# A change to a kernel

A Trainium2 kernel in Tile. Each change is traced through the code before it is run; then its result is given, and at the end why.

## The inputs

The reference program's inputs, by name, type and shape:

~~~text
x: float32 [8, 256, 256]
ctx_768: float32 [8, 256, 192]
L0_attn_W_qkvb: float32 [256, 3088]
L0_attn_W_o: float32 [1024, 256]
L0_attn_ln_g: float32 [256]
L0_attn_ln_b: float32 [256]
L0_xattn_Wq: float32 [256, 1024]
L0_xattn_Wk: float32 [192, 1024]
L0_xattn_Wv: float32 [192, 1024]
L0_xattn_Wout: float32 [1024, 256]
L0_xattn_bout: float32 [256]
L0_ffn_router_w: float32 [256, 8]
L0_ffn_w1: float32 [8, 256, 1024]
L0_ffn_w2: float32 [8, 1024, 256]
~~~

## The kernel

This version passes the check below. Parts that the changes do not touch are left out, as marked.

~~~python
from contextlib import ExitStack
import concourse.bass as bass
import concourse.tile as tile
from concourse import mybir
from concourse.masks import make_identity
from concourse._compat import with_exitstack
F32 = mybir.dt.float32
F32R = mybir.dt.float32r
I32 = mybir.dt.int32
AF = mybir.ActivationFunctionType
ALU = mybir.AluOpType
AX = mybir.AxisListType
PSUM = bass.MemoryType.PSUM
DRAM = bass.MemoryType.DRAM
P = 128
EPS = 1e-5
D_BUFS = 3
KV_AT = 9
MIX_AT = 1.5
FIN_AT = 1.5
EXPAND = 2
T_LAG = 3
A_LAG = 4
O_LAG = 6
P_BUFS = 3
PE_EVERY = 1000
@with_exitstack
def decoder_layer(
    ctx: ExitStack,
    tc: tile.TileContext,
    x: bass.AP,
    ctx_768: bass.AP,
    w_qkvb: bass.AP,
    w_o: bass.AP,
    ln_g: bass.AP,
# ... lines 36 to 45 left out
):
    nc = tc.nc
    T, S, D = x.shape
    GR = S // P
    GT = T * P
    NT = T * S
    DC = D // P
    H, HD = 16, 64
    HE = w_qkvb.shape[1] // H
    HH = H // 4
    HW = HH * HD
    XH, XD = 8, 128
    CC = 96
    E, _, F = w1.shape
    FC = F // P
    CAP = NT // E
    G = NT // P
    NJ = NT // P
    J = P // T
    NI = P // J
    const = ctx.enter_context(tc.tile_pool(name="const", bufs=1))
    ident = const.tile([P, P], F32, name="ident")
    make_identity(nc, ident)
    minus = const.tile([P, P], F32R, name="minus")
    nc.vector.tensor_scalar(minus, ident, -1.0, None, ALU.mult)
    eps = const.tile([P, 1], F32, name="eps")
    nc.gpsimd.memset(eps, EPS)
    same = const.tile([P, J], F32, name="same")
    nc.gpsimd.memset(same, 0.0)
    for k in range(T):
        nc.gpsimd.affine_select(
            out=same, in_=same, compare_op=ALU.not_equal, fill=1.0,
            base=-J * k, pattern=[[-1, J]], channel_multiplier=1,
        )
    dram = ctx.enter_context(tc.tile_pool(name="dram", bufs=1, space=DRAM))
    RW = 2 * D + 2
    slots = dram.tile([E * CAP, RW], F32, name="slots")
    qd = dram.tile([XH, P, 2, NT], F32, name="qd")
    kd = dram.tile([XH, P, 2, 2, 4, 256], F32, name="kd")
    vd = dram.tile([XH, NJ, 2, P, XD], F32, name="vd")
    md = dram.tile([4 * GR, T, P, HH * T], F32, name="md")
    res = ctx.enter_context(tc.tile_pool(name="res", bufs=1))
    xr = res.tile([P, G, D], F32, name="xr")
    small = ctx.enter_context(tc.tile_pool(name="small", bufs=4))
    rw = res.tile([P, DC, E], F32, name="rw")
    mv3 = res.tile([P, G, 2], F32, name="mv3")
    scores = res.tile([P, G, E], F32, name="scores")
    token = res.tile([P, G], I32, name="token")
    nc.gpsimd.iota(token, pattern=[[P, G]], base=0, channel_multiplier=1)
    spare = res.tile([P, G], F32, name="spare")
    nc.vector.tensor_scalar(spare, token, float(E * CAP), None, ALU.add)
    enum_i = res.tile([P, G, E], I32, name="enum_i")
    nc.gpsimd.iota(enum_i, pattern=[[0, G], [1, E]], base=-E, channel_multiplier=0)
    enum = res.tile([P, G, E], F32, name="enum")
    nc.vector.tensor_copy(enum, enum_i)
    before = const.tile([P, 2, P], F32, name="before")
    nc.gpsimd.memset(before, 1.0)
    nc.gpsimd.affine_select(
        out=before[:, 0, :], in_=before[:, 0, :], compare_op=ALU.is_gt, fill=0.0,
        base=0, pattern=[[1, P]], channel_multiplier=-1,
    )
    def statistics(src, n):
        mv = small.tile([P, n, 2], F32, tag="mv", name="mv")
        for i in range(n):
            st = small.tile([P, 6], F32, tag="st", name="st")
            nc.vector.bn_stats(st, src[:, i, :])
            nc.vector.bn_aggr(mv[:, i, :], st)
        inverse_root(mv)
        return mv
    def inverse_root(mv):
        n = mv.shape[1]
        sd = small.tile([P, n], F32, tag="sd", name="sd")
        nc.scalar.activation(sd, mv[:, :, 1], AF.Sqrt, bias=eps)
        nc.vector.reciprocal(mv[:, :, 1], sd)
    def normalise(dst, src, mv, i):
        nc.vector.tensor_scalar(dst, src, mv[:, i, 0:1], mv[:, i, 1:2], ALU.subtract, ALU.mult)
    def split(hi, lo, src, scale=None):
        if scale is None:
            nc.scalar.copy(hi, src)
            nc.vector.tensor_tensor(lo, src, hi, ALU.subtract)
        else:
            nc.scalar.mul(hi, src, scale)
            nc.vector.scalar_tensor_tensor(lo, src, scale, hi, ALU.mult, ALU.subtract)
    def split_product(hi, lo, ps):
        nc.scalar.copy(hi, ps)
        nc.tensor.matmul(ps, minus, hi, start=False, stop=True, skip_group_check=True)
        nc.scalar.copy(lo, ps)
    def product(dst, lhs, rhs, start=True, stop=True):
        n = len(lhs)
        for i, ((ah, al), (bh, bl)) in enumerate(zip(lhs, rhs)):
            nc.tensor.matmul(dst, ah, bh, start=(start and i == 0), stop=False)
            nc.tensor.matmul(dst, ah, bl, start=False, stop=False)
            nc.tensor.matmul(dst, al, bh, start=False, stop=(stop and i == n - 1))
    with ExitStack() as l1:
        b1 = l1.enter_context(tc.tile_pool(name="b1", bufs=1))
        ps_m = l1.enter_context(tc.tile_pool(name="ps_m", bufs=2, space=PSUM))
        ps_t = l1.enter_context(tc.tile_pool(name="ps_t", bufs=1, space=PSUM))
        ps_f = l1.enter_context(tc.tile_pool(name="ps_f", bufs=3, space=PSUM))
        ps_k = l1.enter_context(tc.tile_pool(name="ps_k", bufs=2, space=PSUM))
        for t in range(T):
            (nc.sync, nc.scalar)[t % 2].dma_start(xr[:, t, :], x[t, 0:P, :])
        w_h = w_qkvb.rearrange("(c p) (h e) -> p c h e", p=P, e=HE)
        def load_weights(hh, kinds):
            parts = []
            for name, off, queues in kinds:
                hi = b1.tile([P, DC, HW], F32R, tag=f"w{name}h", name=f"w{name}h")
                lo = b1.tile([P, DC, HW], F32R, tag=f"w{name}l", name=f"w{name}l")
                ws = b1.tile([P, DC, HH, HD], F32, tag=f"ws{name}", name=f"ws{name}")
                for c in range(DC):
                    queues[c].dma_start(ws[:, c], w_h[:, c, hh * HH : (hh + 1) * HH, off : off + HD])
                split(hi, lo, ws.rearrange("p c h d -> p c (h d)"))
                parts.append((hi, lo))
            return parts
        both = (nc.sync, nc.scalar)
        KQ = (("k", HD, both), ("q", 0, both))
        V = (("v", 2 * HD, (nc.sync, nc.sync)),)
        wb_s = b1.tile([P, DC, H], F32, name="wb_s")
        for c in range(DC):
            nc.gpsimd.dma_start(wb_s[:, c, :], w_h[:, c, :, 3 * HD])
        wb = b1.tile([P, DC, 2, H], F32R, name="wb")
        split(wb[:, :, 0, :], wb[:, :, 1, :], wb_s)
        def transposed(dst_h, dst_l, src):
            tp = ps_t.tile([P, 4, P], F32, tag="tp", name="tp")
            for c in range(DC):
                nc.tensor.transpose(tp[:, c, :], src[:, c * P : (c + 1) * P], ident)
            split(dst_h, dst_l, tp[:, 0:DC, :])
        norms = {}
        def first_norm(g):
            mv = b1.tile([P, T, 2], F32, tag="mv1", name="mv1", bufs=2)
            for t in range(T):
                st = small.tile([P, 6], F32, tag="st", name="st")
                nc.vector.bn_stats(st, xr[:, g * T + t, :])
                nc.vector.bn_aggr(mv[:, t, :], st)
            inverse_root(mv)
            hTh = b1.tile([P, DC, GT], F32R, tag="hTh", name="hTh", bufs=2)
            hTl = b1.tile([P, DC, GT], F32R, tag="hTl", name="hTl", bufs=2)
            beta = b1.tile([P, T, H], F32, tag="beta", name="beta", bufs=2)
            norms[g] = (mv, hTh, hTl, beta)
            yield 0.1
            for t in range(T):
                hs = b1.tile([P, D], F32, tag="h", name="h", bufs=2)
                normalise(hs, xr[:, g * T + t, :], mv, t)
                tok = slice(t * P, (t + 1) * P)
                transposed(hTh[:, :, tok], hTl[:, :, tok], hs)
                yield 0.25
            for t in range(T):
                tok = slice(t * P, (t + 1) * P)
                bp = ps_f.tile([P, 512], F32, tag="f", name="bp")
                for c in range(DC):
                    nc.tensor.matmul(
                        bp[:, 0 : 2 * H], hTh[:, c, tok], wb[:, c].rearrange("p a h -> p (a h)"),
                        start=(c == 0), stop=False,
                    )
                for c in range(DC):
                    nc.tensor.matmul(bp[:, 0:H], hTl[:, c, tok], wb[:, c, 0, :], start=False, stop=(c == DC - 1))
                nc.vector.tensor_reduce(
                    beta[:, T - 1 - t, :], bp[:, 0 : 2 * H].rearrange("p (a h) -> p h a", a=2), AX.X, ALU.add
                )
                yield 0.45
            nc.vector.tensor_scalar(beta, beta, -1.0, 87.0, ALU.mult, ALU.min)
            nc.scalar.activation(beta, beta, AF.Exp)
            nc.vector.tensor_scalar(beta, beta, 1.0, None, ALU.add)
            nc.vector.reciprocal(beta, beta)
            yield 0.1
        def keys_values():
            with ExitStack() as kv:
                kp = kv.enter_context(tc.tile_pool(name="kv", bufs=1))
                ctx_rows = ctx_768.rearrange("b s c -> (b s) c").rearrange("(j p) c -> p j c", p=P)
                W4 = 4 * XD
                NH = NJ // 2
                def weights(w, name, hq):
                    hi = kp.tile([CC, 2, W4], F32R, tag=f"{name}h", name=f"{name}h")
                    lo = kp.tile([CC, 2, W4], F32R, tag=f"{name}l", name=f"{name}l")
                    for c in range(2):
                        ws = kp.tile([CC, W4], F32, tag="wst", name="wst")
                        nc.sync.dma_start(ws, w[c * CC : (c + 1) * CC, hq * W4 : (hq + 1) * W4])
                        split(hi[:, c, :], lo[:, c, :], ws)
                    return hi, lo
                for half in range(2):
                    cT = [kp.tile([CC, 2, NH * P], F32R, tag=f"cT{lev}", name=f"cT{lev}") for lev in "hl"]
                    for j in range(0, NH, 4):
                        cs = kp.tile([P, 4, 2 * CC], F32, tag="cs", name="cs")
                        j0 = half * NH + j
                        nc.sync.dma_start(cs, ctx_rows[:, j0 : j0 + 4, :])
                        for c in range(2):
                            tp = ps_k.tile([P, 4, P], F32, tag="f", name="tp")
# ... lines 232 to 240 left out
                    for hq in range(XH // 4):
                        wkh, wkl = weights(wk, "wk", hq)
                        wvh, wvl = weights(wv, "wv", hq)
                        for a in range(4):
                            cols = slice(a * XD, (a + 1) * XD)
                            for b in range(2):
# ... lines 247 to 250 left out
                                ps = ps_k.tile([P, 512], F32, tag="f", name="ps")
# ... lines 252 to 254 left out
                                ev = kp.tile([P, 2, 512], F32R, tag="ev", name="ev", bufs=2)
# ... lines 256 to 261 left out
                        for j in range(NH):
                            keys = slice(j * P, (j + 1) * P)
                            ps = ps_k.tile([P, 512], F32, tag="f", name="ps")
# ... lines 265 to 268 left out
                            ev = kp.tile([P, 2, 512], F32R, tag="ev", name="ev", bufs=2)
# ... lines 270 to 276 left out
        def make_steps(c, t, st):
# ... lines 278 to 280 left out
            qt = b1.tile([P, 2, HW], F32, tag="qt", name="qt", bufs=2)
            for dst, (wh, wl), row, first in ((kt, st["w"][0], 2 * T - 2 - t, 1), (qt, st["w"][1], t, 0)):
                ps = ps_m.tile([P, 2, HW], F32, tag="mm", name="mm")
# ... lines 284 to 289 left out
                e = b1.tile([P, 2, HW], F32, tag="e", name="e", bufs=2)
# ... lines 291 to 297 left out
        def dots(t, st):
            for r in (t, t + 1):
                for row, n, other in (
                    (2 * T - 1 - r, r, st["k"][:, T - 1 - r, :]), (r, r + 1, st["q"][:, r - t, :])
                ):
                    for s in range(0, n, 4):
                        m = min(4, n - s)
                        steps = slice(T - s - m, T - s)
                        prod = b1.tile([P, 4, HW], F32, tag="prod", name="prod", bufs=3)
# ... lines 307 to 314 left out
        def solve(c, st):
# ... lines 316 to 319 left out
            w = b1.tile([P, T, HH], F32, tag="w", name="w")
# ... lines 321 to 326 left out
            xs = b1.tile([P, 2 * T, T, HH], F32, tag="xs", name="xs")
            nc.vector.memset(xs, 0.0)
            nc.vector.memset(xs.rearrange("p a b h -> p (a b) h")[:, T * T : 2 * T * T : T + 1, :], 1.0)
            tmp = b1.tile([P, 9 * 4 * HH], F32, tag="tmp", name="tmp")
# ... lines 331 to 340 left out
            mo = b1.tile([P, T, HH, T], F32, tag="mo", name="mo")
            nc.vector.tensor_copy(mo, xs[:, 0:T, ::-1, :].rearrange("p t r h -> p r h t"))
            nc.sync.dma_start(md[c].rearrange("r p x -> p r x"), mo.rearrange("p r h t -> p r (h t)"))
            mc = b1.tile([P, NI, HH * T], F32, tag="mc", name="mc", bufs=2)
# ... lines 345 to 349 left out
        def mix(c, st, ap):
# ... lines 351 to 353 left out
            A = HW // P
            wo = ap.tile([P, A, D], F32, tag="wo", name="wo")
            nc.sync.dma_start(wo, w_o.rearrange("(c p) d -> p c d", p=P)[:, hh * A : (hh + 1) * A, :])
            loT = ap.tile([P, A, GT], F32, tag="loT", name="loT")
            loT_v = loT.rearrange("p a (x i) -> p a x i", i=NI)
            for i in range(0, NI, 2):
                ps = ps_f.tile([P, 2, HW], F32, tag="f", name="ps")
# ... lines 361 to 365 left out
                v = ap.tile([P, 2, HW], F32, tag="v", name="v", bufs=2)
                nc.scalar.copy(v, ps)
                mx = ap.tile([P, 2, HH, P], F32, tag="mx", name="mx", bufs=1)
# ... lines 369 to 376 left out
                op = ps_f.tile([P, 2, A, P], F32, tag="f", name="op")
# ... lines 378 to 388 left out
            if first:
                sums[g] = ap.tile([P, T, D], F32, tag="hs", name="hs")
            for t in range(0, T, 2):
                ps = ps_f.tile([P, 2, D], F32, tag="f", name="ps")
# ... lines 393 to 402 left out
        def finish(g, ap):
            rows = ap.tile([P, 3, D], F32, tag="rows", name="rows")
# ... lines 405 to 418 left out
            hTh = b1.tile([P, DC, GT], F32R, tag="hTh", name="h2Th", bufs=2)
            hTl = b1.tile([P, DC, GT], F32R, tag="hTl", name="h2Tl", bufs=2)
            for t in range(T):
                h2 = b1.tile([P, D], F32, tag="h", name="h2", bufs=2)
# ... lines 423 to 429 left out
            for h in range(XH):
                ws = ap.tile([P, DC, XD], F32, tag="wqs", name="wqs")
                nc.sync.dma_start(ws, wq_v[:, :, h * XD : (h + 1) * XD])
                wh = ap.tile([P, DC, XD], F32R, tag="wqh", name="wqh")
                wl = ap.tile([P, DC, XD], F32R, tag="wql", name="wql")
                split(wh, wl, ws, 1.5 * XD ** -0.5)
                for b in range(GT // 512):
                    cols = slice(b * 512, (b + 1) * 512)
                    ps = ps_k.tile([P, 512], F32, tag="f", name="ps")
# ... lines 439 to 442 left out
                    ev = ap.tile([P, 2, 512], F32R, tag="qv", name="qv", bufs=2)
                    split_product(ev[:, 0, :], ev[:, 1, :], ps)
                    q0 = g * GT + b * 512
                    nc.sync.dma_start(qd[h, :, :, q0 : q0 + 512], ev.bitcast(F32))
                    yield 1.35
        def run(gen):
            for _ in gen:
                pass
        def at(priority, gen):
            here = tc.cur_priority
            tc.cur_priority = priority
            run(gen)
            tc.cur_priority = here
        run(first_norm(0))
        for t in range(T):
            (nc.sync, nc.scalar)[t % 2].dma_start(xr[:, T + t, :], x[t, P : 2 * P, :])
        empty = b1.tile([P, RW], F32, tag="prod", name="empty", bufs=3)
        nc.gpsimd.memset(empty, 0.0)
        nc.gpsimd.memset(empty[:, RW - 1 :].bitcast(I32), NT)
        nc.sync.dma_start(
            slots.rearrange("(p a) w -> p a w", p=P), empty.unsqueeze(1).to_broadcast([P, E * CAP // P, RW])
        )
        nc.sync.dma_start(rw, router_w.rearrange("(c p) e -> p c e", p=P))
        base = tc.cur_priority
        CH = 1000
        ap = l1.enter_context(tc.tile_pool(name="ap", bufs=1))
        at(base + int(KV_AT * CH), keys_values())
        for c in range(len(chunks)):
            tc.cur_priority = base + c * CH
            st = {"w": load_weights(chunks[c][1], KQ) if c == 0 or chunks[c][1] != chunks[c - 1][1] else st["w"]}
            st["k"] = b1.tile([P, T, HW], F32, tag="k", name="k", bufs=2)
            st["z"] = b1.tile([P, 2 * T, HH], F32, tag="z", name="z", bufs=2)
            st["c"] = b1.tile([P, 2 * T, T, HH], F32, tag="cg", name="cg", bufs=2)
            nc.gpsimd.memset(st["c"], 0.0)
            for t in range(0, T, 2):
                make_steps(c, t, st)
# ... lines 479 to 486 left out
    with ExitStack() as l2:
        p2 = l2.enter_context(tc.tile_pool(name="l2", bufs=2))
        ps_s = l2.enter_context(tc.tile_pool(name="ps_s", bufs=3, space=PSUM))
        ps_a = l2.enter_context(tc.tile_pool(name="ps_a", bufs=2, space=PSUM))
        NB = 4
        NQ = 2 * P
        wout_v = wout.rearrange("(h p) d -> p h d", p=P)
        blocks = [(g, h, b) for g in range(GR) for h in range(XH) for b in range(T // 2)]
        NBL = len(blocks)
# ... lines 496 to 498 left out
        def load_keys(g, h):
            ks = []
            for b in range(NB):
                k = p2.tile([P, 2, 512], F32R, tag="k", name="k", bufs=5)
                nc.scalar.dma_start(
                    k.rearrange("p l (f x) -> p l f x", f=2).bitcast(F32), kd[h, :, :, :, b, :]
                )
                ks.append(k)
            heads[(g, h)] = [ks, None, None]
        def load_values(g, h):
            vs = []
            for c in range(NB):
                v = p2.tile([P, 4, 2, XD], F32R, tag="v", name="v", bufs=5)
                nc.scalar.dma_start(
                    v.bitcast(F32), vd[h, 4 * c : 4 * c + 4].rearrange("a l p d -> p a l d")
                )
                vs.append(v)
            ws = p2.tile([P, D], F32, tag="wos", name="wos", bufs=1)
            nc.scalar.dma_start(ws, wout_v[:, h, :])
            wh = p2.tile([P, D], F32R, tag="woh", name="woh", bufs=1)
            wl = p2.tile([P, D], F32R, tag="wol", name="wol", bufs=1)
            nc.gpsimd.tensor_copy(wh, ws)
            nc.gpsimd.tensor_tensor(wl, ws, wh, ALU.subtract)
            heads[(g, h)][1:] = [vs, (wh, wl)]
        def load_queries(g, h, b):
            q = p2.tile([P, 2, 2 * NQ], F32R, tag="q", name="q", bufs=2)
            q0 = g * GT + b * NQ
            nc.scalar.dma_start(q.bitcast(F32), qd[h, :, :, q0 : q0 + 2 * NQ])
            for o in range(2):
                queries[(g, h, b + o)] = q[:, :, o * NQ : (o + 1) * NQ]
        rows = {}
        def logits(u, i):
            blk, o = divmod(u, 2)
            g, h, b = blocks[blk]
            if i == 0:
                rows[u] = ([], small.tile([P, 2], F32, tag="mx", name="mx"))
# ... lines 535 to 537 left out
            if i % 2 == 0:
                sp.append(ps_s.tile([P, 1024], F32, tag="s", name="s"))
# ... lines 540 to 543 left out
        def greatest(u, half):
            sp, mx = rows[u]
            nc.vector.tensor_reduce(mx[:, half : half + 1], sp[half], AX.X, ALU.max)
            if half == 1:
                nm = small.tile([P, 1], F32, tag="nm", name="nm")
                nc.vector.tensor_scalar(nm, mx[:, 0:1], mx[:, 1:2], -1.0, ALU.max, ALU.mult)
                rows[u] = (sp, nm, small.tile([P, 2], F32, tag="sm", name="sm"))
        weights = {}
        def softmax(u, half):
            sp, nm, sm = rows[u]
            blk, o = divmod(u, 2)
            if blk not in weights:
                weights[blk] = p2.tile([P, 2, 2048], F32, tag="pe", name="pe", bufs=P_BUFS)
            pe = weights[blk][:, o, :]
            if on_pe[blk]:
                dst = pe.rearrange("p (j b k) -> p b j k", b=NB, k=32)[:, 2 * half : 2 * half + 2]
                src = sp[half].rearrange("p (b j k) -> p b j k", b=2, k=32)
            else:
                dst, src = pe[:, half * 1024 : (half + 1) * 1024], sp[half]
            nc.scalar.activation(dst, src, AF.Exp, bias=nm, accum_out=sm[:, half : half + 1])
        scales = {}
        def row_sums(u):
            sm = rows.pop(u)[2]
            rs = small.tile([P, 1], F32, tag="rs", name="rs", bufs=16)
            nc.vector.tensor_reduce(rs, sm, AX.X, ALU.add)
            nc.vector.reciprocal(rs, rs)
            scales[u] = rs
        spread = {}
        def shuffle(blk):
            if on_pe[blk]:
                return
            pe = weights.pop(blk).rearrange("p o (b x) -> p o b x", b=NB)
            d = p2.tile([P, 2, NB, 512], F32, tag="d", name="d", bufs=D_BUFS)
            for a in range(NB):
                for b in range(NB):
                    nc.sync.dma_start(d[b * 32 : (b + 1) * 32, :, a, :], pe[a * 32 : (a + 1) * 32, :, b, :])
            spread[blk] = d
        turned = {}
        def turn(blk, c):
            hi = p2.tile([P, 2, NQ], F32R, tag="pTh", name="pTh", bufs=6)
            lo = p2.tile([P, 2, NQ], F32R, tag="pTl", name="pTl", bufs=6)
            if on_pe[blk]:
                pe = weights[blk]
                tp = ps_s.tile([P, 2, NQ], F32, tag="s", name="tp")
# ... lines 588 to 595 left out
            else:
                d = spread[blk].rearrange("p o a (j k) -> p j (o a) k", k=32)
                f = p2.tile([P, 2, NQ], F32, tag="pT", name="pT", bufs=3)
# ... lines 599 to 607 left out
        def attend(blk, c):
            g, h, _ = blocks[blk]
            v = heads[(g, h)][1][c // 2]
            if c == 0:
                att[blk] = ps_a.tile([P, 2, NQ], F32, tag="ap", name="ap")
            hi, lo = turned.pop((blk, c))
            a0 = c % 2 * 2
            product(
                att[blk][:, 0, :], [(v[:, a0 + a, 0, :], v[:, a0 + a, 1, :]) for a in range(2)],
                [(hi[:, a, :], lo[:, a, :]) for a in range(2)], start=(c == 0), stop=(c == 7),
            )
        outs = {}
        def outputs(blk):
            oT = p2.tile([P, 2, NQ], F32R, tag="oT", name="oT")
            split(oT[:, 0, :], oT[:, 1, :], att[blk][:, 0, :])
            outs[blk] = oT
        def project(blk):
            g, h, _ = blocks[blk]
            oT = outs.pop(blk)
            yp = att[blk]
            for o in range(2):
                cols = slice(o * P, (o + 1) * P)
                product(yp[:, o, :], [(oT[:, 0, cols], oT[:, 1, cols])], [heads[(g, h)][2]])
        def add_up(blk):
            g, h, b = blocks[blk]
            yp = att.pop(blk)
            for o in range(2):
                xt = xr[:, g * T + 2 * b + o, :]
                nc.vector.scalar_tensor_tensor(xt, yp[:, o, :], scales.pop(2 * blk + o), xt, ALU.mult, ALU.add)
        def tile_of(n):
            return n % GR * T + n // GR
        def route(tiles):
            lo, hi = tiles[0], tiles[-1] + 1
            for i in tiles:
                st = small.tile([P, 6], F32, tag="st", name="st")
                nc.vector.bn_stats(st, xr[:, i, :])
                nc.vector.bn_aggr(mv3[:, i, :], st)
            inverse_root(mv3[:, lo:hi, :])
            for i in tiles:
                h3 = p2.tile([P, D], F32, tag="h3", name="h3", bufs=2)
                normalise(h3, xr[:, i, :], mv3, i)
                tp = ps_s.tile([P, 1024], F32, tag="s", name="tp")
                for c in range(DC):
                    nc.tensor.transpose(tp[:, c * P : (c + 1) * P], h3[:, c * P : (c + 1) * P], ident)
                hT = p2.tile([P, DC, P], F32, tag="h3T", name="h3T", bufs=1)
                nc.scalar.copy(hT, tp[:, 0 : DC * P].rearrange("p (c t) -> p c t", c=DC))
                for c in range(DC):
                    nc.tensor.matmul(tp[:, 512 : 512 + E], hT[:, c, :], rw[:, c, :], start=(c == 0), stop=(c == DC - 1))
                nc.vector.tensor_copy(scores[:, i % T * GR + i // T, :], tp[:, 512 : 512 + E])
        counted = []
        scatters = []
        def dispatch(n0, n1):
            n = n1 - n0
            per = slice(n0, n1)
            def wide(a):
                return a.unsqueeze(2).to_broadcast([P, n, E])
            def new(name, *shape):
                return p2.tile([P, *shape], F32, tag=name, name=name, bufs=1)
            pr = new("pr", n, E)
            t1 = new("t1", n)
            sc = scores[:, per, :]
            nc.vector.tensor_reduce(t1, sc, AX.X, ALU.max)
            nc.vector.tensor_tensor(pr, sc, wide(t1), ALU.subtract)
            nc.scalar.activation(pr, pr, AF.Exp)
            nc.vector.tensor_reduce(t1, pr, AX.X, ALU.add)
            nc.vector.reciprocal(t1, t1)
            nc.vector.tensor_tensor(pr, pr, wide(t1), ALU.mult)
            gate = new("gate", n)
            nc.vector.tensor_reduce(gate, pr, AX.X, ALU.max)
            nc.vector.tensor_tensor(pr, pr, wide(gate), ALU.is_equal)
            nc.vector.tensor_tensor(pr, pr, enum[:, per, :], ALU.mult)
            first = new("first", n)
            nc.vector.tensor_reduce(first, pr, AX.X, ALU.min)
            oh = new("oh", n, E)
            nc.vector.tensor_tensor(oh, enum[:, per, :], wide(first), ALU.is_equal)
            up = [new(f"up{i}", n + 1, E) for i in range(2)]
            if counted:
                nc.vector.tensor_copy(up[0][:, 0, :], counted[0])
            else:
                nc.vector.memset(up[0][:, 0, :], 0.0)
            nc.vector.tensor_copy(up[0][:, 1:, :], oh)
            d = 1
            while d <= n:
                nc.vector.tensor_copy(up[1][:, 0:d, :], up[0][:, 0:d, :])
                nc.vector.tensor_tensor(up[1][:, d:, :], up[0][:, d:, :], up[0][:, : n + 1 - d, :], ALU.add)
                up = up[::-1]
                d *= 2
            if n1 < G:
                last = new("last", E)
                nc.vector.tensor_copy(last, up[0][:, n, :])
                counted.append(last)
            cnt = ps_s.tile([P, 1024], F32, tag="s", name="cnt")[:, 0 : n * E].rearrange("p (n e) -> p n e", e=E)
            nc.tensor.matmul(cnt, before[:, 0, :], oh, start=True, stop=False)
            nc.tensor.matmul(cnt, before[:, 1, :], up[0][:, 0:n, :], start=False, stop=True)
            nc.vector.tensor_tensor(pr, cnt, oh, ALU.mult)
            at = new("at", n)
            nc.vector.tensor_reduce(at, pr, AX.X, ALU.add)
            over = new("over", n)
            nc.vector.tensor_scalar(over, at, float(CAP), None, ALU.is_ge)
            nc.vector.tensor_scalar(first, first, float(CAP), float(E * CAP), ALU.mult, ALU.add)
            nc.vector.tensor_tensor(at, at, first, ALU.add)
            nc.vector.tensor_tensor(t1, spare[:, per], at, ALU.subtract)
            nc.vector.tensor_tensor(t1, t1, over, ALU.mult)
            nc.vector.tensor_tensor(at, at, t1, ALU.add)
            put = p2.tile([P, n], I32, tag="put", name="put", bufs=1)
            nc.vector.tensor_copy(put, at)
            for k in range(0, n, 7):
                m = min(7, n - k)
                row = p2.tile([P, m, RW], F32, tag="pe", name="row", bufs=P_BUFS)
                for o in range(m):
                    i = tile_of(n0 + k + o)
                    normalise(row[:, o, 0:D], xr[:, i, :], mv3, i)
                    nc.scalar.copy(row[:, o, D : 2 * D], xr[:, i, :])
                nc.vector.tensor_copy(row[:, :, RW - 2], gate[:, k : k + m])
                nc.vector.tensor_copy(row[:, :, RW - 1].bitcast(I32), token[:, n0 + k : n0 + k + m])
                for o in range(m):
                    scatters.append(nc.gpsimd.indirect_dma_start(
                        out=slots,
                        out_offset=bass.IndirectOffsetOnAxis(ap=put[:, k + o : k + o + 1], axis=0),
                        in_=row[:, o, :],
                        in_offset=None,
                        bounds_check=E * CAP - 1,
                        oob_is_err=False,
                    ))
        seq = list(range(NBL))
        for i in range(1, NBL):
            if on_pe[i]:
                seq[i - 1], seq[i] = seq[i], seq[i - 1]
        N = 2 * NBL
# ... lines 737 to 739 left out
        def stage(u, lag):
            i, o = divmod(u - lag, 2)
            return (seq[i], o) if 0 <= i < NBL else (None, o)
        for u in range(N + O_LAG + 1):
            tb, to = stage(u, T_LAG)
            ab, ao = stage(u, A_LAG)
            ob, oo = stage(u, O_LAG)
            for i in range(4):
                if u < N:
                    logits(u, i)
                if tb is not None:
                    turn(tb, 4 * to + i)
                if u < N and i % 2 == 1:
                    greatest(u, i // 2)
                if 1 <= u <= N and i % 2 == 0:
                    softmax(u - 1, i // 2)
                if ab is not None:
                    attend(ab, 4 * ao + i)
            if 1 <= u <= N:
                row_sums(u - 1)
            if u >= 2 and u % 2 == 0 and u // 2 - 1 < NBL:
                shuffle(u // 2 - 1)
            if ob is not None and oo == 0:
                outputs(ob)
                project(ob)
                add_up(ob)
                g, h, b = blocks[ob]
                if h == XH - 1 and g == 0 and b == T // 2 - 1:
                    route(range(0, T))
                if h == XH - 1 and g == 1 and b == T // 2 - 2:
                    route(range(T, 2 * T - 2))
                if h == XH - 1 and g == 1 and b == T // 2 - 1:
                    route(range(2 * T - 2, 2 * T))
            nb = (u + 1) // 2
            if u % 2 == 1 and nb < NBL:
                if blocks[nb] not in queries:
                    load_queries(*blocks[nb])
                if blocks[nb][0:2] not in heads:
                    load_keys(*blocks[nb][0:2])
            i = (u - A_LAG) // 2 + 1
            if 0 <= i < NBL and heads[blocks[seq[i]][0:2]][1] is None:
                load_values(*blocks[seq[i]][0:2])
        dispatch(0, G - 4)
        dispatch(G - 4, G)
        for g in range(GR):
            nc.sync.dma_start(
                out[:, g * P : (g + 1) * P, :].rearrange("t p d -> p t d"), xr[:, g * T : (g + 1) * T, :]
            )
    with ExitStack() as l3:
        wp = l3.enter_context(tc.tile_pool(name="l3w", bufs=2))
        p3 = l3.enter_context(tc.tile_pool(name="l3", bufs=2))
        ps_t = l3.enter_context(tc.tile_pool(name="ps_t3", bufs=2, space=PSUM))
        ps_h = l3.enter_context(tc.tile_pool(name="ps_h", bufs=2, space=PSUM))
        ps_o = l3.enter_context(tc.tile_pool(name="ps_o", bufs=2, space=PSUM))
        def load_expert(e):
            a = wp.tile([P, DC, F], F32, tag="w1", name="w1_s")
            nc.sync.dma_start(a, w1[e].rearrange("(c p) f -> p c f", p=P))
            b = wp.tile([P, FC, D], F32, tag="w2", name="w2_s")
            nc.sync.dma_start(b, w2[e].rearrange("(c p) d -> p c d", p=P))
            return a, b
        def split_expert(a, b):
            ah = wp.tile([P, DC, F], F32R, tag="w1h", name="w1h")
            al = wp.tile([P, DC, F], F32R, tag="w1l", name="w1l")
            bh = wp.tile([P, FC, D], F32R, tag="w2h", name="w2h")
            bl = wp.tile([P, FC, D], F32R, tag="w2l", name="w2l")
            for hi, lo, src in ((ah, al, a), (bh, bl, b)):
                nc.vector.tensor_copy(hi, src)
                nc.gpsimd.tensor_tensor(lo, src, hi, ALU.subtract)
            return ah, al, bh, bl
        raw = load_expert(0)
        ready = [split_expert(*raw)]
        raw = load_expert(1)
        CT = CAP // P
        for e in range(E):
            w1h, w1l, w2h, w2l = ready.pop(0)
            if e + 1 < E:
                ready.append(split_expert(*raw))
            if e + 2 < E:
                raw = load_expert(e + 2)
            xe = p3.tile([P, CT, RW], F32, tag="xe", name="xe")
            nc.scalar.dma_start(xe, slots[e * CAP : (e + 1) * CAP, :].rearrange("(a p) w -> p a w", p=P))
            tp = ps_t.tile([P, DC, CT, P], F32, tag="tp", name="tp")
            for c in range(DC):
                for a in range(CT):
                    nc.tensor.transpose(tp[:, c, a, :], xe[:, a, c * P : (c + 1) * P], ident)
            xT = [p3.tile([P, DC, CAP], F32R, tag=f"xT{lev}", name=f"xT{lev}") for lev in "hl"]
            split(xT[0], xT[1], tp.rearrange("p c a t -> p c (a t)"))
            ge = []
            for f in range(0, FC, 2):
                hp = ps_h.tile([P, 2, CAP], F32, tag="hp", name="hp")
# ... lines 830 to 835 left out
                gs = p3.tile([P, 2, CAP], F32, tag="gs", name="gs", bufs=4)
                nc.scalar.activation(gs, hp, AF.Gelu_apprx_tanh)
                gh = p3.tile([P, 2, CAP], F32R, tag="gh", name="gh", bufs=8)
                gl = p3.tile([P, 2, CAP], F32R, tag="gl", name="gl", bufs=8)
                nc.vector.tensor_copy(gh, gs)
                nc.vector.tensor_tensor(gl, gs, gh, ALU.subtract)
                ge += [(gh[:, o, :], gl[:, o, :]) for o in range(2)]
            for a in range(CT):
                cols = slice(a * P, (a + 1) * P)
                op = ps_o.tile([P, 512], F32, tag="op", name="op")
# ... lines 846 to 849 left out
                y = p3.tile([P, D], F32, tag="y", name="y", bufs=4)
                nc.vector.scalar_tensor_tensor(
                    y, op[:, 0:D], xe[:, a, RW - 2 : RW - 1], xe[:, a, D : 2 * D], ALU.mult, ALU.add
                )
                nc.gpsimd.indirect_dma_start(
                    out=out.rearrange("t s d -> (t s) d"),
                    out_offset=bass.IndirectOffsetOnAxis(ap=xe[:, a, RW - 1 : RW].bitcast(I32), axis=0),
                    in_=y,
                    in_offset=None,
                    bounds_check=NT - 1,
                    oob_is_err=False,
                )
_INS = [
# ... lines 863 to 866 left out
_OUTS = [((8, 256, 256), "float32")]
def kernel(**inputs):
# ... lines 869 to 875 left out
    for name in _INS:
        a = _np.ascontiguousarray(inputs[name])
        arrays[f"in_{name}_dram"] = a
        args.append(nc.dram_tensor(f"in_{name}_dram", a.shape, _mybir.dt.from_np(a.dtype), kind="ExternalInput").ap())
    for i, (shape, dtype) in enumerate(_OUTS):
        dt = _mybir.dt.from_np(_np.dtype(dtype))
        args.append(nc.dram_tensor(f"out_{i}_dram", shape, dt, kind="ExternalOutput").ap())
# ... lines 883 to 888 left out
~~~

## The check

Each version is built for the chip and then run in the instruction-level simulator with its race detector on. The run must end, and the outputs must be finite and agree with the reference within bounds. A version can fail by a data race, a semaphore race, a deadlock, NaN or inf, wrong values, a read of memory that it has not written, or a refusal by the build. The simulator fills memory that was never written with NaN and refuses most reads of bytes that still belong to an earlier tile. Tile gives a tile its slot at its first write; tiles of one tag take their slots in the order in which the code first writes them, while other ready work may be reordered; a deadlock over slots is found when the kernel is built.

## Change 1, to the kernel above

~~~diff
--- before.py
+++ after.py
@@ -15,6 +15,8 @@
 P = 128
 EPS = 1e-5
 D_BUFS = 3
+ROUTE_N = 3
+XE_BUFS = 4
 KV_AT = 9
 MIX_AT = 1.5
 FIN_AT = 1.5
@@ -66,8 +68,6 @@
     const = ctx.enter_context(tc.tile_pool(name="const", bufs=1))
     ident = const.tile([P, P], F32, name="ident")
     make_identity(nc, ident)
-    minus = const.tile([P, P], F32R, name="minus")
-    nc.vector.tensor_scalar(minus, ident, -1.0, None, ALU.mult)
     eps = const.tile([P, 1], F32, name="eps")
     nc.gpsimd.memset(eps, EPS)
     same = const.tile([P, J], F32, name="same")
@@ -78,8 +78,7 @@
             base=-J * k, pattern=[[-1, J]], channel_multiplier=1,
         )
     dram = ctx.enter_context(tc.tile_pool(name="dram", bufs=1, space=DRAM))
-    RW = 2 * D + 2
-    slots = dram.tile([E * CAP, RW], F32, name="slots")
+    table = dram.tile([NT + 1, 2 * D], F32, name="table")
     qd = dram.tile([XH, P, 2, NT], F32, name="qd")
     kd = dram.tile([XH, P, 2, 2, 4, 256], F32, name="kd")
     vd = dram.tile([XH, NJ, 2, P, XD], F32, name="vd")
@@ -92,12 +91,14 @@
     scores = res.tile([P, G, E], F32, name="scores")
     token = res.tile([P, G], I32, name="token")
     nc.gpsimd.iota(token, pattern=[[P, G]], base=0, channel_multiplier=1)
-    spare = res.tile([P, G], F32, name="spare")
-    nc.vector.tensor_scalar(spare, token, float(E * CAP), None, ALU.add)
-    enum_i = res.tile([P, G, E], I32, name="enum_i")
-    nc.gpsimd.iota(enum_i, pattern=[[0, G], [1, E]], base=-E, channel_multiplier=0)
+    after = res.tile([P, G], F32, name="after")
+    nc.vector.tensor_scalar(after, token, -float(NT), None, ALU.add)
+    rank = const.tile([P, P], F32, name="rank")
+    CT = CAP // P
+    NS = E * CT
+    taken = res.tile([P, NS], I32, name="taken")
+    gates = res.tile([P, 2, NS], F32, name="gates")
     enum = res.tile([P, G, E], F32, name="enum")
-    nc.vector.tensor_copy(enum, enum_i)
     before = const.tile([P, 2, P], F32, name="before")
     nc.gpsimd.memset(before, 1.0)
     nc.gpsimd.affine_select(
@@ -144,6 +145,14 @@
         ps_k = l1.enter_context(tc.tile_pool(name="ps_k", bufs=2, space=PSUM))
         for t in range(T):
             (nc.sync, nc.scalar)[t % 2].dma_start(xr[:, t, :], x[t, 0:P, :])
+        minus = b1.tile([P, P], F32R, name="minus")
+        nc.vector.tensor_scalar(minus, ident, -1.0, None, ALU.mult)
+        number = b1.tile([P, P], I32, name="number")
+        nc.gpsimd.iota(number, pattern=[[1, P]], base=0, channel_multiplier=0)
+        nc.vector.tensor_copy(rank, number)
+        number = b1.tile([P, G, E], I32, name="number2")
+        nc.gpsimd.iota(number, pattern=[[0, G], [1, E]], base=-E, channel_multiplier=0)
+        nc.vector.tensor_copy(enum, number)
         w_h = w_qkvb.rearrange("(c p) (h e) -> p c h e", p=P, e=HE)
         def load_weights(hh, kinds):
             parts = []
@@ -456,12 +465,9 @@
         run(first_norm(0))
         for t in range(T):
             (nc.sync, nc.scalar)[t % 2].dma_start(xr[:, T + t, :], x[t, P : 2 * P, :])
-        empty = b1.tile([P, RW], F32, tag="prod", name="empty", bufs=3)
+        empty = b1.tile([1, 2 * D], F32, tag="prod", name="empty", bufs=3)
         nc.gpsimd.memset(empty, 0.0)
-        nc.gpsimd.memset(empty[:, RW - 1 :].bitcast(I32), NT)
-        nc.sync.dma_start(
-            slots.rearrange("(p a) w -> p a w", p=P), empty.unsqueeze(1).to_broadcast([P, E * CAP // P, RW])
-        )
+        nc.sync.dma_start(table[NT : NT + 1, :], empty)
         nc.sync.dma_start(rw, router_w.rearrange("(c p) e -> p c e", p=P))
         base = tc.cur_priority
         CH = 1000
@@ -634,28 +640,30 @@
             for o in range(2):
                 xt = xr[:, g * T + 2 * b + o, :]
                 nc.vector.scalar_tensor_tensor(xt, yp[:, o, :], scales.pop(2 * blk + o), xt, ALU.mult, ALU.add)
-        def tile_of(n):
-            return n % GR * T + n // GR
-        def route(tiles):
-            lo, hi = tiles[0], tiles[-1] + 1
+        def norm_rows(tiles):
             for i in tiles:
                 st = small.tile([P, 6], F32, tag="st", name="st")
                 nc.vector.bn_stats(st, xr[:, i, :])
                 nc.vector.bn_aggr(mv3[:, i, :], st)
-            inverse_root(mv3[:, lo:hi, :])
-            for i in tiles:
-                h3 = p2.tile([P, D], F32, tag="h3", name="h3", bufs=2)
-                normalise(h3, xr[:, i, :], mv3, i)
-                tp = ps_s.tile([P, 1024], F32, tag="s", name="tp")
-                for c in range(DC):
-                    nc.tensor.transpose(tp[:, c * P : (c + 1) * P], h3[:, c * P : (c + 1) * P], ident)
-                hT = p2.tile([P, DC, P], F32, tag="h3T", name="h3T", bufs=1)
-                nc.scalar.copy(hT, tp[:, 0 : DC * P].rearrange("p (c t) -> p c t", c=DC))
-                for c in range(DC):
-                    nc.tensor.matmul(tp[:, 512 : 512 + E], hT[:, c, :], rw[:, c, :], start=(c == 0), stop=(c == DC - 1))
-                nc.vector.tensor_copy(scores[:, i % T * GR + i // T, :], tp[:, 512 : 512 + E])
+        rows_of = table[0:NT, :].rearrange("(t g p) w -> p g t w", p=P, g=GR)
+        def route(i):
+            g, t = divmod(i, T)
+            h3 = p2.tile([P, D], F32, tag="h3", name="h3", bufs=2)
+            normalise(h3, xr[:, i, :], mv3, i)
+            nc.sync.dma_start(rows_of[:, g, t, 0:D], h3)
+            tp = ps_s.tile([P, 1024], F32, tag="s", name="tp")
+            for c in range(DC):
+                nc.tensor.transpose(tp[:, c * P : (c + 1) * P], h3[:, c * P : (c + 1) * P], ident)
+            hT = p2.tile([P, DC, P], F32, tag="h3T", name="h3T", bufs=1)
+            nc.scalar.copy(hT, tp[:, 0 : DC * P].rearrange("p (c t) -> p c t", c=DC))
+            for c in range(DC):
+                nc.tensor.matmul(tp[:, 512 : 512 + E], hT[:, c, :], rw[:, c, :], start=(c == 0), stop=(c == DC - 1))
+            nc.vector.tensor_copy(scores[:, t * GR + g, :], tp[:, 512 : 512 + E])
+        def keep_rows(g):
+            xg = xr[:, g * T : (g + 1) * T, :]
+            nc.sync.dma_start(rows_of[:, g, :, D : 2 * D], xg)
+            nc.sync.dma_start(out[:, g * P : (g + 1) * P, :].rearrange("t p d -> p t d"), xg)
         counted = []
-        scatters = []
         def dispatch(n0, n1):
             n = n1 - n0
             per = slice(n0, n1)
@@ -676,10 +684,9 @@
             nc.vector.tensor_reduce(gate, pr, AX.X, ALU.max)
             nc.vector.tensor_tensor(pr, pr, wide(gate), ALU.is_equal)
             nc.vector.tensor_tensor(pr, pr, enum[:, per, :], ALU.mult)
-            first = new("first", n)
-            nc.vector.tensor_reduce(first, pr, AX.X, ALU.min)
+            nc.vector.tensor_reduce(t1, pr, AX.X, ALU.min)
             oh = new("oh", n, E)
-            nc.vector.tensor_tensor(oh, enum[:, per, :], wide(first), ALU.is_equal)
+            nc.vector.tensor_tensor(oh, enum[:, per, :], wide(t1), ALU.is_equal)
             up = [new(f"up{i}", n + 1, E) for i in range(2)]
             if counted:
                 nc.vector.tensor_copy(up[0][:, 0, :], counted[0])
@@ -696,39 +703,45 @@
                 last = new("last", E)
                 nc.vector.tensor_copy(last, up[0][:, n, :])
                 counted.append(last)
-            cnt = ps_s.tile([P, 1024], F32, tag="s", name="cnt")[:, 0 : n * E].rearrange("p (n e) -> p n e", e=E)
+            ps = ps_s.tile([P, 1024], F32, tag="s", name="cnt")
+            cnt = ps[:, 0 : n * E].rearrange("p (n e) -> p n e", e=E)
             nc.tensor.matmul(cnt, before[:, 0, :], oh, start=True, stop=False)
             nc.tensor.matmul(cnt, before[:, 1, :], up[0][:, 0:n, :], start=False, stop=True)
             nc.vector.tensor_tensor(pr, cnt, oh, ALU.mult)
-            at = new("at", n)
-            nc.vector.tensor_reduce(at, pr, AX.X, ALU.add)
-            over = new("over", n)
-            nc.vector.tensor_scalar(over, at, float(CAP), None, ALU.is_ge)
-            nc.vector.tensor_scalar(first, first, float(CAP), float(E * CAP), ALU.mult, ALU.add)
-            nc.vector.tensor_tensor(at, at, first, ALU.add)
-            nc.vector.tensor_tensor(t1, spare[:, per], at, ALU.subtract)
-            nc.vector.tensor_tensor(t1, t1, over, ALU.mult)
-            nc.vector.tensor_tensor(at, at, t1, ALU.add)
-            put = p2.tile([P, n], I32, tag="put", name="put", bufs=1)
-            nc.vector.tensor_copy(put, at)
-            for k in range(0, n, 7):
-                m = min(7, n - k)
-                row = p2.tile([P, m, RW], F32, tag="pe", name="row", bufs=P_BUFS)
-                for o in range(m):
-                    i = tile_of(n0 + k + o)
-                    normalise(row[:, o, 0:D], xr[:, i, :], mv3, i)
-                    nc.scalar.copy(row[:, o, D : 2 * D], xr[:, i, :])
-                nc.vector.tensor_copy(row[:, :, RW - 2], gate[:, k : k + m])
-                nc.vector.tensor_copy(row[:, :, RW - 1].bitcast(I32), token[:, n0 + k : n0 + k + m])
-                for o in range(m):
-                    scatters.append(nc.gpsimd.indirect_dma_start(
-                        out=slots,
-                        out_offset=bass.IndirectOffsetOnAxis(ap=put[:, k + o : k + o + 1], axis=0),
-                        in_=row[:, o, :],
-                        in_offset=None,
-                        bounds_check=E * CAP - 1,
-                        oob_is_err=False,
-                    ))
+            pos = new("pos", n)
+            nc.vector.tensor_reduce(pos, pr, AX.X, ALU.add)
+            half = new("half", n, CT)
+            nc.vector.tensor_scalar(half[:, :, 0], pos, float(P), None, ALU.is_lt)
+            nc.vector.tensor_scalar(t1, pos, float(P), None, ALU.is_ge)
+            nc.vector.scalar_tensor_tensor(half[:, :, 1], pos, float(CAP), t1, ALU.is_lt, ALU.mult)
+            nc.vector.scalar_tensor_tensor(pos, t1, -float(P), pos, ALU.mult, ALU.add)
+            place = p2.tile([P, n, P], F32, tag="pe", name="place", bufs=P_BUFS)
+            nc.vector.tensor_tensor(
+                place, rank.unsqueeze(1).to_broadcast([P, n, P]), pos.unsqueeze(2).to_broadcast([P, n, P]),
+                ALU.is_equal,
+            )
+            sel = p2.tile([P, n, 2, E, CT], F32, tag="pT", name="sel", bufs=3)
+            nc.vector.tensor_tensor(
+                sel[:, :, 0], oh.unsqueeze(3).to_broadcast([P, n, E, CT]),
+                half.unsqueeze(2).to_broadcast([P, n, E, CT]), ALU.mult,
+            )
+            sel_v = sel.rearrange("p n a e c -> p n a (e c)")
+            for a, val in ((1, gate), (0, after[:, per])):
+                nc.vector.tensor_tensor(
+                    sel_v[:, :, a], sel_v[:, :, 0], val.unsqueeze(2).to_broadcast([P, n, NS]), ALU.mult
+                )
+            slot = ps[:, 512 : 512 + 2 * NS]
+            for i in range(n):
+                nc.tensor.matmul(
+                    slot, place[:, i, :], sel_v[:, i].rearrange("p a s -> p (a s)"), start=(i == 0), stop=(i == n - 1)
+                )
+            flat = gates.rearrange("p a s -> p (a s)")
+            if n0 == 0:
+                nc.vector.tensor_copy(flat, slot)
+            else:
+                nc.vector.tensor_tensor(flat, flat, slot, ALU.add)
+            if n1 == G:
+                nc.vector.tensor_scalar(taken, gates[:, 0, :], float(NT), None, ALU.add)
         seq = list(range(NBL))
         for i in range(1, NBL):
             if on_pe[i]:
@@ -740,6 +753,7 @@
         def stage(u, lag):
             i, o = divmod(u - lag, 2)
             return (seq[i], o) if 0 <= i < NBL else (None, o)
+        todo = []
         for u in range(N + O_LAG + 1):
             tb, to = stage(u, T_LAG)
             ab, ao = stage(u, A_LAG)
@@ -764,12 +778,20 @@
                 project(ob)
                 add_up(ob)
                 g, h, b = blocks[ob]
-                if h == XH - 1 and g == 0 and b == T // 2 - 1:
-                    route(range(0, T))
-                if h == XH - 1 and g == 1 and b == T // 2 - 2:
-                    route(range(T, 2 * T - 2))
-                if h == XH - 1 and g == 1 and b == T // 2 - 1:
-                    route(range(2 * T - 2, 2 * T))
+                if h == XH - 1:
+                    norm_rows(range(g * T + 2 * b, g * T + 2 * b + 2))
+                    n = {(0, 3): T, (1, 2): T - 2, (1, 3): 2}.get((g, b), 0)
+                    if n:
+                        i1 = g * T + 2 * b + 2
+                        inverse_root(mv3[:, i1 - n : i1, :])
+                        todo += range(i1 - n, i1)
+                    if b == T // 2 - 1:
+                        keep_rows(g)
+            for _ in range(1 if len(todo) < T and ob and blocks[ob][0] == 0 else ROUTE_N):
+                if todo:
+                    route(todo.pop(0))
+                    if not todo and ob == NBL - 2:
+                        dispatch(0, G - 4)
             nb = (u + 1) // 2
             if u % 2 == 1 and nb < NBL:
                 if blocks[nb] not in queries:
@@ -779,12 +801,9 @@
             i = (u - A_LAG) // 2 + 1
             if 0 <= i < NBL and heads[blocks[seq[i]][0:2]][1] is None:
                 load_values(*blocks[seq[i]][0:2])
-        dispatch(0, G - 4)
+        while todo:
+            route(todo.pop(0))
         dispatch(G - 4, G)
-        for g in range(GR):
-            nc.sync.dma_start(
-                out[:, g * P : (g + 1) * P, :].rearrange("t p d -> p t d"), xr[:, g * T : (g + 1) * T, :]
-            )
     with ExitStack() as l3:
         wp = l3.enter_context(tc.tile_pool(name="l3w", bufs=2))
         p3 = l3.enter_context(tc.tile_pool(name="l3", bufs=2))
@@ -802,22 +821,27 @@
             al = wp.tile([P, DC, F], F32R, tag="w1l", name="w1l")
             bh = wp.tile([P, FC, D], F32R, tag="w2h", name="w2h")
             bl = wp.tile([P, FC, D], F32R, tag="w2l", name="w2l")
-            for hi, lo, src in ((ah, al, a), (bh, bl, b)):
-                nc.vector.tensor_copy(hi, src)
-                nc.gpsimd.tensor_tensor(lo, src, hi, ALU.subtract)
+            nc.scalar.copy(ah, a)
+            nc.gpsimd.tensor_tensor(al, a, ah, ALU.subtract)
+            nc.scalar.copy(bh, b)
+            nc.vector.tensor_tensor(bl, b, bh, ALU.subtract)
             return ah, al, bh, bl
         raw = load_expert(0)
         ready = [split_expert(*raw)]
         raw = load_expert(1)
-        CT = CAP // P
         for e in range(E):
             w1h, w1l, w2h, w2l = ready.pop(0)
             if e + 1 < E:
                 ready.append(split_expert(*raw))
             if e + 2 < E:
                 raw = load_expert(e + 2)
-            xe = p3.tile([P, CT, RW], F32, tag="xe", name="xe")
-            nc.scalar.dma_start(xe, slots[e * CAP : (e + 1) * CAP, :].rearrange("(a p) w -> p a w", p=P))
+            xe = p3.tile([P, CT, 2 * D], F32, tag="xe", name="xe", bufs=XE_BUFS)
+            for a in range(CT):
+                s = e * CT + a
+                nc.gpsimd.indirect_dma_start(
+                    out=xe[:, a, :], out_offset=None, in_=table,
+                    in_offset=bass.IndirectOffsetOnAxis(ap=taken[:, s : s + 1], axis=0),
+                )
             tp = ps_t.tile([P, DC, CT, P], F32, tag="tp", name="tp")
             for c in range(DC):
                 for a in range(CT):
@@ -847,13 +871,14 @@
                     op[:, 0:D], [(gh[:, cols], gl[:, cols]) for gh, gl in ge],
                     [(w2h[:, f, :], w2l[:, f, :]) for f in range(FC)],
                 )
+                s = e * CT + a
                 y = p3.tile([P, D], F32, tag="y", name="y", bufs=4)
                 nc.vector.scalar_tensor_tensor(
-                    y, op[:, 0:D], xe[:, a, RW - 2 : RW - 1], xe[:, a, D : 2 * D], ALU.mult, ALU.add
+                    y, op[:, 0:D], gates[:, 1, s : s + 1], xe[:, a, D : 2 * D], ALU.mult, ALU.add
                 )
                 nc.gpsimd.indirect_dma_start(
                     out=out.rearrange("t s d -> (t s) d"),
-                    out_offset=bass.IndirectOffsetOnAxis(ap=xe[:, a, RW - 1 : RW].bitcast(I32), axis=0),
+                    out_offset=bass.IndirectOffsetOnAxis(ap=taken[:, s : s + 1], axis=0),
                     in_=y,
                     in_offset=None,
                     bounds_check=NT - 1,
~~~

### Trace

1. The hunks in order.
 - `ROUTE_N`, `XE_BUFS`: constants.
 - `minus`: moves from `const` to `b1`.
 - DRAM `slots` becomes `table` [NT+1, 2D].
 - `spare` becomes `after`. New `rank`, `taken`, `gates`; `enum_i` goes and `CT` moves up.
 - `b1` gains `number` twice, which fills `rank` and `enum`.
 - `empty` becomes one zero row.
 - `route` handles one tile and writes `table`. `norm_rows` and `keep_rows` are new.
 - `dispatch` builds slot lists by matmul in place of scatters.
 - A `todo` list drives routing. The final `out` DMAs move into `keep_rows`.
 - `split_expert` changes engines.
 - `xe` is gathered through `taken`; `y` uses `gates`.

2. Sizes. `_OUTS` gives T=8, S=256, D=256, so NT=2048, GR=2, G=16, DC=2. The code writes two columns of `half`, which is [P, n, CT], and `CAP = NT // E` with E=8 from `w1`, so CAP=256, CT=2, NS=16. T//2=4, NBL=64, N=128.

3. Are the moved names written before they are read? `minus` is written at the start of l1, before `split_product` can run in `keys_values` or `finish`. `rank` and `enum` are copied from `number` in l1 and first read in l2's `dispatch`; both live in `const`/`res`, which outlive b1. The second `number` holds 16·8 ints, 512 bytes, the same as the first, so a shared slot or two tags both work. Could l2 still use `minus` after b1 closes? The printed l2 calls `split` and `product` but not `split_product`, the helper that uses `minus`. Part of `turn` is unseen; its printed else branch stages through SBUF tile `f`, and no printed line there names `minus`.

4. SBUF in l2, since k, v, pe and d make it large. Const: -512 for `minus`, +512 for `rank`. Res: spare 64 and enum_i 512 go; after 64, taken 64 and gates 128 come: -320. Dispatch tags at n=12: first, at, over and put (64 each, padded) go; pos 64 and half 96 come: -96. `place` is 12·128·4 = 6144 bytes in a pe slot of 16384; `sel` is 12·2·16·4 = 1536 in a pT slot of 2048. This phase shrinks, so it fits where it fitted before.

5. SBUF in l1. b1 gains 512 for `minus` and 512 or 1024 for `number`; res loses 320: net 704 or 1216. The printed tiles before the change add to: b1 102080, ap 40960, kv 46080, res 18240, const 2144, small 1408, total 210912 bytes, against about 208 KiB. The new printed total is 211616 or 212128, leaving about 1,200 or 700 bytes. Tiles in the left-out lines of `mix`, `solve` or `finish` are not known, so the total cannot be formed; the printed lines stay under.

6. SBUF in l3. `gh` with bufs=8 suggests FC=8, F=1024: wp holds 6 tags × 8192 × 2 = 98304. p3: xe 4096×4, xT 2048×2×2, gs 8192, gh and gl 32768, y 4096, together 69632. With res and const this is about 190 KB, far below the limit.

7. The routing schedule by hand. g=0's tiles enter `todo` at block 31 (u=68): len is 8, not below T, so three are routed; u=69 has len 5 and g=0, so one; u=70 is g=1, three; u=71 the last. Block 62 is (1,7,2), at u=130: i1=14, n=6, tiles 8..13; three at u=130, three at u=131, where `not todo and ob == NBL - 2` holds, so `dispatch(0, 12)` runs once. Does it have its scores? Columns `t * GR + g` 0..11 mean t 0..5 for both g, that is tiles 0..5 and 8..13: all routed. u=132 adds 14 and 15 and routes both. Then `while todo` is empty and `dispatch(12, 16)` sees 12..15, t=6 and 7. `ob` None or 0 only selects ROUTE_N with an empty list.

8. Statistics. `norm_rows` runs after `add_up(ob)` with h=7, and that call updates tiles 2b and 2b+1 of g. `inverse_root` covers 0:8, 8:14 and 14:16, each once, after `bn_aggr` for all of them. `keep_rows(g)` follows b=3, when all eight tiles are final.

9. PSUM slots and deadlock. At the end of iteration u, logits(u) holds two of three "s" slots until softmax at u+1. Route's `tp` takes the third, freed by its own transposes, copies and matmuls, which take xr, mv3, rw and ident as inputs. The next logits then gets that slot, and its second tile needs softmax(u, 0), issued at i=0. No cycle appears. In dispatch at u=131 logits, softmax and turn have ended (turn's last is u=130), so `place` and `sel` come after all pe and pT users in code order.

10. PSUM banks in dispatch. `cnt` uses 96 columns of bank 0; `slot` is columns 512..543, bank 1. The `start=(i == 0)` matmul clears only its own bank, and `cnt` is consumed by `pr` before `sel` can exist. The Trainium skill on PSUM says a first matmul clears bits over its whole 2 KiB bank; no other group is open there.

11. Values. `pos` counts earlier tokens of the same expert. pos=5: half=(1,0), place row 5. pos=200: t1=1, half=(0,1), pos becomes 72. pos=300: half=(0,0), pos becomes 172, no match. `sel` a=1 is written from a=0 before a=0 is overwritten in place by `after`. Each slot sums at most one token: token-2048, or 0 when empty. The final add of NT gives the token, or 2048, the zero row. Column e·2+c equals `s = e * CT + a`, and the partition equals the rank: consistent with xe, gate and the scatter. `gates` is copied on the first dispatch, so the later add reads written bytes.

12. Operand legality. Every PSUM read is on vector or scalar; each tensor_tensor has at most one PSUM input (`flat, slot`). Broadcasts have at most three free dimensions. GpSimd's `al` subtraction uses SBUF alone. `taken` is an I32 output of whole numbers.

13. DRAM. Does the gather read unwritten rows? `rows_of` row (t·2+g)·128+p matches `token`; the left halves come from sixteen `route` calls, the right from two `keep_rows`, row 2048 from `empty`. Index 2048 is inside 2049 rows. The gather names the whole `table`, so Tile's tracked accesses order it after those writes. The DMA guide in the Trainium skill says queue placement does not order dependent DMAs; here the tracker's semaphore does. On `out`, `keep_rows` writes before the scatters, ordered likewise; index 2048 is dropped by `bounds_check=NT - 1` with `oob_is_err=False`.

14. Engine order in l3. Pool now carries gathers, `al` and scatters. `al` for e+1 waits for e-1's matmuls, which need e-1's gather, earlier in code. Four xe slots only loosen this.

15. Weighing. No certain fault was found. The riskiest new access is the indirect gather from `table`, closed by row 2048's `table[NT : NT + 1, :]` write and the full cover by `route` and `keep_rows`. The remaining doubt is the l1 space margin of about 1,200 or 700 bytes before unseen tiles, a build refusal if it breaks. The forecast is a pass.

Verdict before the run: it passes the check (chance of passing: 80 in 100).

### Result

The version passed the check.

## Why change 1 passed

A near version read memory that it had not written, or went out of bounds:

~~~text
RuntimeError: Attempt to read data for sbuf tensor scores_107 (id: 12) accessed memory that's partially uninitialized
~~~

From that version to this one:

~~~diff
--- before.py
+++ after.py
@@ -16,5 +16,5 @@
 EPS = 1e-5
 D_BUFS = 3
-ROUTE_N = 1
+ROUTE_N = 3
 XE_BUFS = 4
 KV_AT = 9
@@ -788,7 +788,9 @@
                     if b == T // 2 - 1:
                         keep_rows(g)
-            for _ in range(ROUTE_N):
+            for _ in range(1 if len(todo) < T and ob and blocks[ob][0] == 0 else ROUTE_N):
                 if todo:
                     route(todo.pop(0))
+                    if not todo and ob == NBL - 2:
+                        dispatch(0, G - 4)
             nb = (u + 1) // 2
             if u % 2 == 1 and nb < NBL:
@@ -800,5 +802,4 @@
             if 0 <= i < NBL and heads[blocks[seq[i]][0:2]][1] is None:
                 load_values(*blocks[seq[i]][0:2])
-        dispatch(0, G - 4)
         while todo:
             route(todo.pop(0))
~~~

The place that could most easily have broken is the order of `route` and `dispatch(0, G - 4)`. That dispatch reads `sc = scores[:, per, :]`, columns 0 to 11. By `scores[:, t * GR + g, :]` these belong to tiles 0 to 5 and 8 to 13, so all of them must be routed first.

The near version routed one tile per trip. Tiles 8 to 13 enter `todo` at u=130 and the last trip is u=134, so only 8 to 12 were routed. Its `dispatch(0, G - 4)` stood before `while todo:`, so tile 13's column 11 was unwritten. The message names `scores_107` as "partially uninitialized", which fits; the reading instruction is not named, likely the `tensor_reduce` of `sc` into `t1`.

The passing version routes three at u=130 and three at u=131, and calls the dispatch only when `if not todo and ob == NBL - 2:` holds, at u=131. Tiles 14 and 15 follow at u=132, before `dispatch(G - 4, G)`. The deciding rule, that every score column is written before a dispatch reads it, comes from the code and the message.

On a chip. No chip run of this version is shown, and a pass in the simulator leaves that open.

The trace in hindsight. Step 7 decided it: "Does it have its scores?" is the question on which the near version failed, and its trips recount correctly. It takes `seq` to be in plain order; `on_pe` is set in left-out lines, though `PE_EVERY = 1000` fits.

Step 15 named the gather from `table` as riskiest, while the near run failed at the reads of `scores`, which step 7 had already closed.

Step 5's printed sums recount, 211616 or 212128 bytes against about 208 KiB, but it could not include unseen tiles; the pass settles that doubt for the build. Step 3 rested partly on unseen lines of `turn`, and step 6 took F=1024 from a buffer count.

To carry over. When per-tile work is spread over loop trips through a queue such as `todo`, count which tiles have been drained when a consumer reads a range of their results, and map that range back to tile numbers, since column order and tile order may differ.
